# A change to a kernel

A Trainium2 kernel in raw Bass for eight cores. Each change is traced through the code before it is run; then its result is given, and at the end why.

## The inputs

From the reference program:

~~~python
kernel_name = 'mk_decoder_postln_d1_seqx_r8_706d42'
~~~

The reference program's inputs, by name, type and shape, before any split over the cores:

~~~text
x: float32 [4, 256, 256]
ctx_1024: float32 [4, 256, 128]
L0_attn_Wq: float32 [2048, 256]
L0_attn_Wk: float32 [1024, 256]
L0_attn_Wv: float32 [1024, 256]
L0_attn_Wo: float32 [256, 2048]
L0_attn_q_norm_w: float32 [128]
L0_attn_k_norm_w: float32 [128]
L0_xattn_in_proj_w: float32 [256, 128]
L0_xattn_conv_w: float32 [256, 1, 4]
L0_xattn_conv_b: float32 [256]
L0_xattn_x_proj_w: float32 [40, 256]
L0_xattn_dt_proj_w: float32 [256, 8]
L0_xattn_dt_proj_b: float32 [256]
L0_xattn_A_log: float32 [256, 16]
L0_xattn_D: float32 [256]
L0_ffn_c_fc: float32 [256, 1024]
L0_ffn_c_proj: float32 [256, 1024]
~~~

## The kernel

This version passes the check below. Parts that the changes do not touch are left out, as marked.

~~~python
import concourse.bass as bass
from concourse import mybir
from contextlib import ExitStack
B, L, HID = 4, 256, 256
P = 128
CORES = 8
HEADS, KV_HEADS, HD = 16, 8, 128
REP = HEADS // KV_HEADS
CTX = 128
DI, NS, RANK, TAPS = 256, 16, 8, 4
FF = 1024
LT = L // P
HC = HID // P
DC = DI // P
# ... lines 15 to 17 left out
STEPS = KV_HEADS
PAD = TAPS - 1
OWN = L // (CORES // B)
SN = NS * DC // STEPS
QUARTERS = NS // SN
CHUNKS = QUARTERS * DC
# ... lines 24 to 26 left out
ROUND = 1.5 * 2.0 ** 23
MASKED = -1e30
PART_SCALE = 1024.0
RING = 4
WARM_UP = (30, 2)
# ... lines 32 to 39 stand in the diff
def decoder_layer(nc, x, xT, ctxT, params, dt_projT, w_qkvT, w_oT, c_fc, c_projT, out):
    f32, f32r, bf16, f16 = mybir.dt.float32, mybir.dt.float32r, mybir.dt.bfloat16, mybir.dt.float16
    ALU = mybir.AluOpType
    ACT = mybir.ActivationFunctionType
    AX = mybir.AxisListType
    ctx = ExitStack()
    with ctx:
        def sb(name, shape, dt=f32):
            return ctx.enter_context(nc.sbuf_tensor(name, shape, dt))
        def sem(name):
            return ctx.enter_context(nc.semaphore(name))
        x_sb = sb("x_sb", [P, LT, HID])
        xT_sb = sb("xT_sb", [P, HC, L])
        ctx_sb = sb("ctx_sb", [P, PAD + L])
        par = sb("par", [P, PARAM_WIDTH])
        dtw_sb = sb("dtw_sb", [BC + RANK, DI])
# ... lines 56 to 66 stand in the diff
                        for r, c in ((0, HC), (RING // 2, FC))]
        at, par_of = 0, {}
# ... lines 69 to 74 left out
        xp_sb = par_of["x_projT"].rearrange("p (c n) -> p c n", c=DC)
        alog_sb = par_of["a_log"]
# ... lines 77 to 83 stand in the diff
        flag_ident = sb("flag_ident", [P, LT, P], bf16)
        eps_rms = sb("eps_rms", [P, 1])
        eps_ln = sb("eps_ln", [P, 1])
        wqk = sb("wqk", [P, 1])
# ... lines 88 to 92 left out
        du = sb("du", [P, DC, L])
        softplus = sb("softplus", [P, 4, DC, L])
        sp_e, sp_w, sp_l, sp_n = [softplus[:, k] for k in range(4)]
        expA = sb("expA", [P, DC * NS])
        A = sb("A", [P, DC, NS])
# ... lines 98 to 104 stand in the diff
        y_sum = sb("y_sum", [P, DC, OWN])
        y = sb("y", [P, DC, OWN])
# ... lines 107 to 109 left out
        lnr = sb("lnr", [P, 2, LT * (REP + 1)])
# ... lines 111 to 117 stand in the diff
        probs = sb("probs", [P, 2, LT, REP, L])
        pT = sb("pT", [P, LT, REP * L])
        attnT = sb("attnT", [P, HEADS - len(SPLIT_HEADS), L])
        attn_parts = [sb(f"attn_{part}", [P, len(SPLIT_HEADS), L], f32r) for part in ("high", "low")]
        taps = probs[:, 0].rearrange("p t j l -> p (t j) l")
# ... lines 123 to 126 left out
        x2p = sb("x2p", [P, 1, HID])
        x2 = sb("x2", [P, 1, HID])
        parts = sb("parts", [P, 2, HC, OWN], f16)
        rounded16 = [softplus[:, 2 * k:2 * k + 2].rearrange("p k c l -> p (k c l)") for k in range(2)]
# ... lines 131 to 137 stand in the diff
        x3 = sb("x3", [P, 1, HID])
# ... lines 139 to 144 left out
        winv = sb("winv", [P, 2])
# ... lines 146 to 151 left out
        xinv = sb("xinv", [P, 1])
# ... lines 153 to 158 stand in the diff
        c_dram = nc.dram_tensor("c_scratch", [NS, OWN], f32, kind="Internal").ap()
# ... lines 160 to 163 left out
        x_in = sem("x_in")
        w_in = [sem(f"w{g}_in") for g in range(KV_HEADS)]
        wo_in = sem("wo_in")
# ... lines 167 to 173 left out
        const_ready = sem("const_ready")
        flag_ready = sem("flag_ready")
        eps_ready = sem("eps_ready")
        wqk_ready = sem("wqk_ready")
# ... lines 178 to 199 left out
        A_ready = sem("A_ready")
# ... lines 201 to 206 stand in the diff
        y_summed = [sem(f"y{i}_summed") for i in range(DC)]
        y_ready = sem("y_ready")
        proj_done = sem("proj_done")
        qkv_ready = [sem(f"qkv{t}_ready") for t in range(LT)]
        x_split = sem("x_split")
# ... lines 212 to 218 stand in the diff
        ln_ready = sem("ln_ready")
        rinv_ready = sem("rinv_ready")
        k_norm_ready = sem("k_norm_ready")
        qkT_done = sem("qkT_done")
        qT_ready = sem("qT_ready")
        kT_ready = sem("kT_ready")
        scores_done = sem("scores_done")
        mx_ready = sem("mx_ready")
        nbias_ready = sem("nbias_ready")
        exp_done = sem("exp_done")
        rsinv_ready = sem("rsinv_ready")
# ... lines 230 to 233 left out
        last_exp = sem("last_exp")
        last_rsinv = sem("last_rsinv")
        last_normed = sem("last_normed")
# ... lines 237 to 239 left out
        pv_done = sem("pv_done")
# ... lines 241 to 243 left out
        attn_ready = sem("attn_ready")
# ... lines 245 to 249 left out
        winv_ready = sem("winv_ready")
        up_scale_ready = sem("up_scale_ready")
        factor_ready = sem("factor_ready")
        w_scaled = [sem(f"w{k + 1}_scaled") for k in range(2)]
# ... lines 254 to 284 left out
        def place_of(head):
            if head in SPLIT_HEADS:
                return head - SPLIT_HEADS.start
            return head if head < SPLIT_HEADS.start else head - len(SPLIT_HEADS)
        def probsT(s, c):
            return PB[:, 0, :] if s + 1 == STEPS and c == 0 else PD[:, c, :]
        def input_of(eng, k):
# ... lines 292 to 300 stand in the diff
            eng.tensor_tensor(y_acc[:, i, 0:half], y_acc[:, i, 0:half], y_acc[:, i, half:], ALU.add)\
                .then_inc(y_paired[i], 1)
            eng.wait_ge(y_paired[i], 1)
            eng.tensor_tensor(y_sum[:, i], y_acc[:, i, 0], y_acc[:, i, 1], ALU.add).then_inc(y_summed[i], 1)
        def weights_split(eng, g):
            if g == WHOLE:
                eng.wait_ge(first_split, 2)
            else:
                eng.wait_ge(w_split, g - WHOLE)
        def weights_read(eng, g):
            if g in SPLIT:
                weights_split(eng, g)
            else:
                eng.wait_ge(proj_done, (g + 1) * LT)
        def reach(eng, s, value):
            if value > 0:
                eng.wait_ge(s, value)
        block = ctx.enter_context(nc.Block())
        @block.sync
        def _(sp):
# ... lines 321 to 336 left out
            for q in range(QUARTERS):
                rows = slice(q * SN, (q + 1) * SN)
# ... lines 339 to 350 left out
        def _(pool):
# ... lines 352 to 367 left out
            def split_weights(g):
                pool.wait_ge(w_in[g], 16)
                if g >= WHOLE + 2:
                    pool.wait_ge(proj_done, (g - 1) * LT)
# ... lines 372 to 374 left out
                nc.gpsimd.tensor_tensor(w_parts[1][:, g % 2], w_sb[:, g % RING], w_parts[0][:, g % 2].bitcast(f32),
                                        ALU.subtract).then_inc(w_split, 1)
            for g in range(WHOLE + 1, 4):
                split_weights(g)
            def normalize(s):
                pool.wait_ge(rsinv_ready, s + 1)
# ... lines 381 to 386 left out
            def add_y(k):
                if k >= DC:
                    pool.wait_ge(prod_ready, k + 1)
                    reach(pool, y_added, k - 2 * DC + 1)
                    nc.gpsimd.tensor_tensor(y_acc[:, k % DC], y_acc[:, k % DC], prod[:, k % 2], ALU.add)\
                        .then_inc(y_added, 1)
            def round_weights(k):
                w, r = ((fc_sb, w1r), (pr_sb, w2q))[k]
                if k == 0:
                    pool.wait_ge(winv_ready, 1)
                    nc.gpsimd.tensor_scalar(w, w, winv[:, 0:1], ROUND, ALU.mult, ALU.add).then_inc(w_scaled[0], 1)
                pool.wait_ge(w_scaled[k], 1)
# ... lines 399 to 409 stand in the diff
                    last = nc.gpsimd.tensor_tensor(wo_low[k], whole, wo_high[:, k].bitcast(f32), ALU.subtract)
                last.then_inc(wo_split, 1)
            for s in range(STEPS - 1):
                for k in CHUNKS_AT[s - 1] if s >= 1 else []:
                    add_y(k)
# ... lines 415 to 429 stand in the diff
        @block.scalar
        def _(act):
            nc.scalar.preload_act_table_set("natural_log_exp_and_others")
            def take_qkv(s):
                reach(act, pv_done, s - 2)
                act.wait_ge(proj_done, s * LT + 1)
                nc.scalar.activation(qkv[:, s % 3, 0], PA[:, 0, :], ACT.Copy).then_inc(qkv_ready[0], 1)
# ... lines 437 to 443 left out
            def inverse_norms(s):
# ... lines 445 to 449 left out
                nc.scalar.activation(rinv[:, s % 2], lnr[:, s % 2], ACT.Exp, scale=-0.5).then_inc(rinv_ready, 1)
            def norm(s):
                take_qkv(s)
                for t in range(LT):
                    squares(s, t)
                inverse_norms(s)
# ... lines 456 to 461 stand in the diff
            def exponentials(s):
                if s + 1 < STEPS:
                    act.wait_ge(nbias_ready, s + 1)
                reach(act, pT_done, s - 1)
                for t in range(LT):
                    if s + 1 == STEPS:
                        act.wait_ge(last_nbias, t + 1)
                    for j in range(REP):
                        k = t * REP + j
                        r = t * (REP + 1) + j
                        last = nc.scalar.activation(probs[:, s % 2, t, j], PC[:, t, j * L:(j + 1) * L], ACT.Exp,
                                                    bias=nbias[:, s % 2, k:k + 1], scale=rinv[:, s % 2, r:r + 1],
                                                    accum_out=rowsum[:, s % 2, k:k + 1])
                    if s + 1 == STEPS:
                        last.then_inc(last_exp, 1)
                if s + 1 < STEPS:
                    last.then_inc(exp_done, 1)
            def decay(k, states=range(SN)):
                q, i = k // DC, k % DC
                act.wait_ge(dt_ready, i + 1)
                act.wait_ge(A_ready, 1)
                act.wait_ge(dA_free, k + 1)
                for n in states:
                    last = nc.scalar.activation(dA[:, k % 2, n, 1:], dt[:, i, 1:], ACT.Exp,
                                                scale=A[:, i, q * SN + n:q * SN + n + 1])
                if states[-1] + 1 == SN:
                    last.then_inc(dA_ready, 1)
            def sum_magnitudes(k):
                act.wait_ge(ffn_in[k], 16)
                weights_read(act, SPLIT.stop - 1)
                weights_read(act, STEPS - 1)
                w, q = ((fc_sb, w1q), (pr_sb, w2q))[k]
                nc.scalar.activation(q, w, ACT.Abs, accum_out=asum[:, k:k + 1]).then_inc(abs_ready, 1)
# ... lines 495 to 498 left out
            for k in range(TAPS):
                bias = cb_sb[:, 1:2] if k == 0 else 0.0
                nc.scalar.activation(taps[:, k], PC[:, 1, k:k + L], ACT.Identity, bias=bias,
                                     scale=cw_sb[:, 1, k:k + 1]).then_inc(tap_ready, 1)
# ... lines 503 to 514 left out
            for i in range(DC):
                act.wait_ge(silu_abs, i + 1)
                nc.scalar.activation(sig[:, i], sig[:, i], ACT.Exp, scale=-1.0).then_inc(silu_exp, 1)
            take_qT(0)
            for i in range(DC):
                act.wait_ge(silu_exp, i + 1)
                nc.scalar.activation(sig[:, i], sig[:, i], ACT.Ln, bias=1.0).then_inc(silu_ln, 1)
# ... lines 522 to 537 left out
            for i in range(DC):
                steps = PD[:, 1, i * L:(i + 1) * L]
                nc.scalar.activation(sp_n[:, i], steps, ACT.Abs, bias=dtb_sb[:, i:i + 1]).then_inc(sp_abs, 1)
                nc.scalar.activation(dt[:, i], steps, ACT.Relu, bias=dtb_sb[:, i:i + 1]).then_inc(sp_relu, 1)
            squares(2, 0)
            squares(2, 1)
# ... lines 544 to 551 stand in the diff
                if s == 3:
                    decay(1)
                take_pT(s - 1)
                if s == 1:
# ... lines 556 to 580 stand in the diff
                    .then_inc(lnv_ready[k], 1)
                act.wait_ge(lnv_ready[k], 1)
                nc.scalar.activation(rstd[:, k, 0:tiles], lnv[:, k, 0:tiles], ACT.Exp, scale=-0.5)\
# ... lines 584 to 586 left out
            nc.scalar.activation(gate, x1[:, :, 0:OWN], ACT.Exp, scale=-1.0).then_inc(gate_exp, 1)
            act.wait_ge(gate_exp, 1)
# ... lines 589 to 594 stand in the diff
                                 scale=PART_SCALE).then_inc(part1_ready, 1)
# ... lines 596 to 605 left out
            nc.scalar.activation(act_qT[:, 0:FC // 2].rearrange("p c n -> p (c n)"),
                                 PA[:, 1, :].bitcast(bf16)[:, 0:FF // 2], ACT.Copy).then_inc(act_qT_ready[0], 1)
            rstd_of(2, 1)
        @block.vector
        def _(dve):
# ... lines 611 to 614 left out
            def take_qkv(s):
                reach(dve, pv_done, s - 2)
                dve.wait_ge(proj_done, (s + 1) * LT)
                nc.vector.tensor_copy(qkv[:, s % 3, 1], PA[:, 1, :]).then_inc(qkv_ready[1], 1)
            dve.wait_ge(par_in, 16)
            nc.vector.scalar_tensor_tensor(wqk[:, :], par_of["q_norm"], SCALE, par_of["k_norm"], ALU.mult, ALU.mult)\
                .then_inc(wqk_ready, 1)
            dve.wait_ge(x_split, 1)
            nc.vector.tensor_tensor(xT_parts[1][:, :, :], xT_sb[:, :, :], xT_parts[0][:, :, :].bitcast(f32),
                                    ALU.subtract).then_inc(x_split, 1)
            dve.wait_ge(in_done, DC)
            for k in range(TAPS):
# ... lines 627 to 630 left out
                else:
                    dve.wait_ge(tap_added, k)
                    nc.vector.scalar_tensor_tensor(conv[:, 0], src, cw_sb[:, 0, k:k + 1], conv[:, 0],
                                                   ALU.mult, ALU.add).then_inc(tap_added, 1)
            dve.wait_ge(first_split, 1)
            nc.vector.tensor_tensor(w_parts[1][:, WHOLE % 2], w_sb[:, WHOLE], w_parts[0][:, WHOLE % 2].bitcast(f32),
                                    ALU.subtract).then_inc(first_split, 1)
# ... lines 638 to 644 left out
            def take_k(s):
                dve.wait_ge(rinv_ready, s + 1)
                for t in range(LT):
                    r = t * (REP + 1) + REP
                    k = qkv[:, s % 3, t, REP * HD:(REP + 1) * HD]
                    last = nc.vector.tensor_scalar(k, k, rinv[:, s % 2, r:r + 1], None, ALU.mult)
                last.then_inc(k_norm_ready, 1)
            def take_kT(s):
                dve.wait_ge(qkT_done, s + 1)
                dve.wait_ge(wqk_ready, 1)
                nc.vector.tensor_scalar(kT[:, :], PB[:, 1, 0:L], wqk[:, 0:1], None, ALU.mult).then_inc(kT_ready, 1)
            def row_max(s):
                if s + 1 == STEPS:
                    for t in range(LT):
                        rows = slice(t * REP, (t + 1) * REP)
                        dve.wait_ge(last_scores, t + 1)
                        nc.vector.tensor_reduce(mx[:, rows], PC[:, t, :].rearrange("p (j k) -> p j k", j=REP), AX.X,
                                                ALU.max).then_inc(last_max, 1)
                        dve.wait_ge(last_max, t + 1)
                        nc.vector.scalar_tensor_tensor(nbias[:, s % 2, rows], mx[:, rows], -1.0,
                                                       rinv[:, s % 2, t * (REP + 1):t * (REP + 1) + REP],
# ... lines 666 to 687 stand in the diff
            def take_attn(s):
                dve.wait_ge(pv_done, s + 1)
                attended = PD[:, 0, :].rearrange("p (j l) -> p j l", j=REP)
                first = place_of(s * REP)
                heads = slice(first, first + REP)
                if s * REP not in SPLIT_HEADS:
                    nc.vector.tensor_copy(attnT[:, heads], attended).then_inc(attn_ready, 1)
                else:
                    nc.vector.tensor_copy(attn_parts[0][:, heads], attended).then_inc(attn_high, 1)
                    dve.wait_ge(attn_high, first // REP + 1)
                    nc.vector.tensor_tensor(attn_parts[1][:, heads], attended, attn_parts[0][:, heads].bitcast(f32),
# ... lines 699 to 709 stand in the diff
                dve.wait_ge(dA_free, k + 3)
                reach(dve, y_added, k - DC - 1)
                dst = y_acc[:, i] if k < DC else prod[:, k % 2]
                nc.vector.tensor_tensor(dst, st[:, :, L - OWN:], c_all[:, q * SN:(q + 1) * SN], ALU.mult)\
                    .then_inc(prod_ready, 1)
# ... lines 715 to 719 left out
            def silu():
                for i in range(DC):
                    dve.wait_ge(sig_ready, i + 1)
                    nc.vector.tensor_tensor(u[:, i], conv[:, i], sig[:, i], ALU.mult).then_inc(u_ready, 1)
            def take_xdbl():
                dve.wait_ge(xdbl_done, 1)
                nc.vector.tensor_copy(xdbl[:, :], PD[0:BC + RANK, 0, 0:L]).then_inc(xdbl_ready, 1)
            def softplus_lost():
                dve.wait_ge(sp_exp, 1)
                nc.vector.tensor_scalar(sp_w, sp_e, 1.0, -1.0, ALU.add, ALU.add).then_inc(sp_w1, 1)
                dve.wait_ge(sp_w1, 1)
                nc.vector.tensor_tensor(sp_n, sp_e, sp_w, ALU.subtract).then_inc(sp_lost, 1)
                dve.wait_ge(sp_lost, 1)
                dve.wait_ge(sp_relu, DC)
                nc.vector.tensor_tensor(dt[:, :, :], dt[:, :, :], sp_n, ALU.add).then_inc(sp_rest, 1)
# ... lines 735 to 738 left out
            def softplus_sum():
                dve.wait_ge(sp_rest, 1)
                dve.wait_ge(sp_gate, 1)
                for i in range(DC):
                    nc.vector.tensor_tensor(dt[:, i], dt[:, i], sp_l[:, i], ALU.add).then_inc(dt_ready, 1)
            def dt_times_u():
                for i in range(DC):
                    dve.wait_ge(dt_ready, i + 1)
                    nc.vector.scalar_tensor_tensor(du[:, i, 0:L - OWN], dt[:, i, 0:L - OWN], flags[:, 0:1],
                                                   u[:, i, 0:L - OWN], ALU.mult, ALU.mult).then_inc(du_ready, 1)
                    nc.vector.tensor_tensor(du[:, i, L - OWN:], dt[:, i, L - OWN:], u[:, i, L - OWN:], ALU.mult)\
                        .then_inc(du_ready, 1)
            def magnitude_of(k):
                dve.wait_ge(abs_summed, k + 1)
                nc.vector.tensor_scalar(wscale[:, k:k + 1], PC[:, k, 0:1], 1.0 / (HID * FF), Q_EPS,
                                        ALU.mult, ALU.max).then_inc(wscale_ready, 1)
                dve.wait_ge(wscale_ready, k + 1)
                nc.vector.reciprocal(winv[:, k:k + 1], wscale[:, k:k + 1]).then_inc(winv_ready, 1)
                if k == 0:
                    nc.vector.tensor_scalar(up_scale[:, :], wscale[:, 0:1], 1.0 / PART_SCALE, None, ALU.mult)\
                        .then_inc(up_scale_ready, 1)
                    dve.wait_ge(up_scale_ready, 1)
                    nc.vector.tensor_scalar(up_root[:, :], up_scale[:, :], LEVELS ** 0.5, None, ALU.mult)\
                        .then_inc(factor_ready, 1)
                else:
                    nc.vector.tensor_scalar(down_c[:, :], wscale[:, 1:2], 1.0 / LEVELS, None, ALU.mult)\
                        .then_inc(factor_ready, 1)
# ... lines 766 to 770 left out
            take_qkv(1)
            take_kT(0)
            silu_exponent()
            silu()
# ... lines 775 to 787 stand in the diff
                else:
                    take_pT(s - 1)
                if s == 1:
# ... lines 791 to 819 stand in the diff
                    softplus_log()
                    take_qkv(s + 2)
                    softplus_sum()
# ... lines 823 to 844 stand in the diff
                nc.vector.bn_stats(stats[:, k, t], src[:, t]).then_inc(stats_ready[k], 1)
                dve.wait_ge(stats_ready[k], t + 1)
                nc.vector.bn_aggr(mv[:, k, t], stats[:, k, t]).then_inc(mv_ready[k], 1)
            def apply(k, t, src, dst, columns):
                return nc.vector.tensor_scalar(dst[:, t, columns], src[:, t, columns], mv[:, k, t, 0:1],
                                               rstd[:, k, t:t + 1], ALU.subtract, ALU.mult)
            x1p = PA[:, :, 0:HID]
# ... lines 852 to 857 stand in the diff
                apply(0, t, x1p, x1, slice(0, OWN)).then_inc(xn_ready[0], 1)
            apply(0, 0, x1p, x1, slice(OWN, HID)).then_inc(xn_ready[0], 1)
            dve.wait_ge(xn_ready[0], LT)
            dve.wait_ge(y_ready, DC)
            nc.vector.tensor_tensor(xy, x1[:, :, 0:OWN], y[:, :, :], ALU.mult).then_inc(xy_ready, 1)
            dve.wait_ge(xy_ready, 1)
            dve.wait_ge(gate_ready, 1)
            nc.vector.tensor_tensor(gated[:, :, :], xy, gate, ALU.mult).then_inc(gated_ready, 1)
            dve.wait_ge(xn_ready[0], LT + 1)
            dve.wait_ge(gT_done, 1)
            nc.vector.tensor_tensor(x2p[:, 0], PB[:, 0, 0:HID], x1[:, 0], ALU.add).then_inc(xp_ready[1], 1)
# ... lines 869 to 872 left out
            apply(1, 0, x2p, x2, slice(0, HID)).then_inc(xn_ready[1], 1)
            dve.wait_ge(part1_ready, 1)
            nc.vector.scalar_tensor_tensor(parts[:, 1], PB[:, 1, 0:HID].rearrange("p (c n) -> p c n", c=HC),
                                           PART_SCALE, parts[:, 0], ALU.mult, ALU.subtract).then_inc(part2_ready, 1)
# ... lines 877 to 885 left out
            nc.vector.tensor_scalar(xmax[:, :], hs[:, :], hs[:, :], Q_EPS, ALU.mult, ALU.max).then_inc(xmax_ready, 1)
            dve.wait_ge(xmax_ready, 1)
            nc.vector.reciprocal(xinv[:, :], xmax[:, :]).then_inc(xinv_ready, 1)
# ... lines 889 to 899 left out
            nc.vector.tensor_copy(act_qT[:, FC // 2:].rearrange("p c n -> p (c n)"),
                                  PB[:, 0, :].bitcast(bf16)[:, 0:FF // 2]).then_inc(act_qT_ready[1], 1)
# ... lines 902 to 909 left out
            apply(2, 0, x3p, x3, slice(0, HID)).then_inc(xn_ready[2], 1)
        @block.tensor
        def _(pe):
# ... lines 913 to 915 left out
            def project(s, t):
                reach(pe, qkv_ready[t], s)
                tokens = slice(t * P, (t + 1) * P)
                if s not in SPLIT:
                    pe.wait_ge(w_in[s], 16)
                    for c in range(HC):
                        last = nc.tensor.matmul(PA[:, t, :], xT_sb[:, c, tokens], w_sb[:, s % RING, c],
                                                start=(c == 0), stop=(c == HC - 1))
                else:
                    pe.wait_ge(x_split, 2)
                    weights_split(pe, s)
                    pairs = [(c, i, j) for c in range(HC) for i, j in ((0, 0), (0, 1), (1, 0))]
                    for n, (c, i, j) in enumerate(pairs):
                        last = nc.tensor.matmul(PA[:, t, :], xT_parts[i][:, c, tokens], w_parts[j][:, s % 2, c],
                                                start=(n == 0), stop=(n == len(pairs) - 1))
                last.then_inc(proj_done, 1)
            def transpose_qk(s):
# ... lines 933 to 938 stand in the diff
                        last = nc.tensor.transpose(dst[:, t * P:(t + 1) * P], qkv[:, s % 3, t, j * HD:(j + 1) * HD],
                                                   ident[:, :])
                last.then_inc(qkT_done, 1)
            def scores(s):
                pe.wait_ge(qT_ready, s + 1)
                pe.wait_ge(kT_ready, s + 1)
                reach(pe, exp_done, s)
                for t in range(LT):
                    for j in range(REP):
                        nc.tensor.matmul(PC[:, t, j * L:(j + 1) * L], qT[:, j * L + t * P:j * L + (t + 1) * P],
                                         kT[:, :], start=True, stop=False)
                        last = nc.tensor.matmul(PC[:, t, j * L + t * P:j * L + (t + 1) * P], flag_ident[:, t],
                                                mask16[:, :], start=False, stop=True)
                    if s + 1 == STEPS:
                        last.then_inc(last_scores, 1)
                if s + 1 < STEPS:
                    last.then_inc(scores_done, 1)
            def transpose_probs(s):
                if s + 1 < STEPS:
                    pe.wait_ge(normed, s + 1)
                else:
                    pe.wait_ge(last_normed, LT * REP)
# ... lines 961 to 971 left out
            def attend(s):
                pe.wait_ge(pT_half0, s + 1)
                pe.wait_ge(pT_half1, s + 1)
                if s + 1 == STEPS:
                    pe.wait_ge(attn_ready, s)
                    for j in range(REP):
                        for c in range(LT):
                            last = nc.tensor.matmul(PD[:, j, 0:L], qkv[:, s % 3, c, (REP + 1) * HD:],
                                                    pT[:, c, j * L:(j + 1) * L], start=(c == 0), stop=(c == LT - 1))
                        last.then_inc(last_pv, 1)
                    return
                for c in range(LT):
                    last = nc.tensor.matmul(PD[:, 0, :], qkv[:, s % 3, c, (REP + 1) * HD:], pT[:, c],
                                            start=(c == 0), stop=(c == LT - 1))
# ... lines 986 to 993 stand in the diff
                        pe.wait_ge(last_attn, h - (HEADS - REP) + 1)
                    for t in range(LT):
                        tokens = slice(t * P, (t + 1) * P)
                        k = place_of(h)
                        if h not in SPLIT_HEADS:
                            products = [(attnT[:, k, tokens], wo_sb[:, h])]
                        else:
                            pe.wait_ge(wo_split, k // REP + 1)
# ... lines 1002 to 1008 stand in the diff
            def low_rank():
                for i in range(DC):
                    pe.wait_ge(u_ready, i + 1)
                    last = nc.tensor.matmul(PD[0:BC + RANK, 0, 0:L], xp_sb[:, i], u[:, i],
                                            start=(i == 0), stop=(i == DC - 1))
                last.then_inc(xdbl_done, 1)
# ... lines 1015 to 1033 left out
            project(1, 1)
            pe.wait_ge(const_ready, 3)
            pe.wait_ge(flag_ready, LT)
            transpose_qk(0)
# ... lines 1038 to 1071 stand in the diff
                    .then_inc(abs_summed, 1)
# ... lines 1073 to 1086 stand in the diff
                last = nc.tensor.transpose(PB[:, 0, i * P:(i + 1) * P], gated[:, i], ident[:, :])
            last.then_inc(gT_done, 1)
# ... lines 1089 to 1156 left out
    for core in range(CORES):
# ... lines 1158 to 1160 left out
        before = max(0, -start)
# ... lines 1162 to 1173 left out
    for core in range(CORES):
# ... lines 1175 to 1177 left out
~~~

## The check

Each version is built for the chip and then run in the instruction-level simulator with its race detector on. The run must end, and the outputs must be finite and agree with the reference within bounds. A version can fail by a data race, a semaphore race, a deadlock, NaN or inf, wrong values, a read of memory that it has not written, or a refusal by the build. The simulator fills memory that was never written with NaN and refuses most reads of bytes that still belong to an earlier tile.

## Change 1, to the kernel above

~~~diff
--- before.py
+++ after.py
@@ -32,8 +32,10 @@
 FILL = (70, 40, 10, 40)
 WHOLE = 1
 SPLIT = range(WHOLE, 5)
-SPLIT_HEADS = range(4, 14)
-CHUNKS_AT = [[], [], [0], [1], [2], [3], [4, 5], [6]]
+SPLIT_HEADS = range(4, 12)
+PAIRS_AT = [[], [], [], [0], [1, 2], [3], []]
+CHUNKS_AT = [[], [], [0], [1], [2], [3]]
+LATE = 6
 PARAMS = (("in_projT", DI), ("conv_w", DC * TAPS), ("conv_b", DC), ("x_projT", DC * (BC + RANK)), ("dt_b", DC),
           ("d_skip", DC), ("a_log", DC * NS), ("q_norm", 1), ("k_norm", 1), ("half_flags", 2))
 PARAM_WIDTH = sum(w for _, w in PARAMS)
@@ -56,11 +58,10 @@
         w_sb = sb("w_sb", [P, RING, HC, GW])
         w_parts = [sb(f"w_{part}", [P, 2, HC, GW], f32r) for part in ("high", "low")]
         xT_parts = [sb(f"xT_{part}", [P, HC, L], f32r) for part in ("high", "low")]
-        x_parts = [m[:, :, :] for m in xT_parts]
         wo_sb = sb("wo_sb", [P, HEADS, HID])
         wo_high = sb("wo_high", [P, len(SPLIT_HEADS), HID], f32r)
         lows = [m.rearrange("p c n -> p (c n)").rearrange("p (h n) -> p h n", n=HID)
-                for m in (w_parts[0][:, 0], w_parts[1][:, 0], w_parts[0][:, 1])]
+                for m in (w_parts[0][:, 0], w_parts[1][:, 0])]
         low_heads = HC * GW // HID
         wo_low = [lows[k // low_heads][:, k % low_heads] for k in range(len(SPLIT_HEADS))]
         fc_sb, pr_sb = [w_sb[:, r:r + RING // 2].rearrange("p r c n -> p (r c n)").rearrange("p (c n) -> p c n", c=c)
@@ -77,7 +78,6 @@
         flags = par_of["half_flags"]
         ident = sb("ident", [P, P])
         ones = sb("ones", [P, P])
-        ident_r = sb("ident_r", [P, P], f32r)
         ident16 = sb("ident16", [P, P], bf16)
         warm = sb("warm", [P, P], bf16)
         mask16 = sb("mask16", [P, P], bf16)
@@ -98,7 +98,7 @@
         b_all = sb("b_all", [P, NS, L])
         c_all = sb("c_all", [P, NS, OWN])
         dA = sb("dA", [P, 2, SN, L])
-        dBu = sb("dBu", [P, SN, L])
+        dBu = sb("dBu", [P, 2, SN, L])
         st = sb("st", [P, SN, L])
         prod = sb("prod", [P, 2, SN, OWN])
         y_acc = sb("y_acc", [P, DC, SN, OWN])
@@ -111,7 +111,6 @@
         rinv = sb("rinv", [P, 2, LT * (REP + 1)])
         qT = sb("qT", [P, REP * L])
         kT = sb("kT", [P, L])
-        mx = sb("mx", [P, LT * REP])
         nbias = sb("nbias", [P, 2, LT * REP])
         rowsum = sb("rowsum", [P, 2, LT * REP])
         rsinv = sb("rsinv", [P, 2, LT * REP])
@@ -131,7 +130,7 @@
         w1r, w1q = [rounded16[0].bitcast(d).rearrange("p (c n) -> p c n", c=HC) for d in (bf16, f16)]
         w2q = rounded16[1].bitcast(bf16).rearrange("p (c n) -> p c n", c=FC)
         act_sq = st[:, :, :].rearrange("p n l -> p (n l)")
-        dBu16 = dBu[:, :, :].rearrange("p n l -> p (n l)").bitcast(bf16)
+        dBu16 = dBu[:, 0].rearrange("p n l -> p (n l)").bitcast(bf16)
         act_q = dBu16[:, 0:FF]
         act_qT = dBu16[:, FF:2 * FF].rearrange("p (c n) -> p c n", c=FC)
         x3p = sb("x3p", [P, 1, HID])
@@ -153,6 +152,7 @@
         o_mul = sb("o_mul", [P, 1])
         PA = ctx.enter_context(nc.psum_tensor("PA", [P, 2, 512], f32))
         PB = ctx.enter_context(nc.psum_tensor("PB", [P, 2, 512], f32))
+        mx = PB[:, 1, L:L + LT * REP]
         PC = ctx.enter_context(nc.psum_tensor("PC", [P, 2, 512], f32))
         PD = ctx.enter_context(nc.psum_tensor("PD", [P, 2, 512], f32))
         b_dram = nc.dram_tensor("b_scratch", [NS, L], f32, kind="Internal").ap()
@@ -201,6 +201,7 @@
         dA_free = sem("dA_free")
         dA_ready = sem("dA_ready")
         dBu_ready = sem("dBu_ready")
+        late_dBu_ready = sem("late_dBu_ready")
         prod_ready = sem("prod_ready")
         y_added = sem("y_added")
         y_paired = [sem(f"y{i}_paired") for i in range(DC)]
@@ -212,7 +213,6 @@
         w_high = sem("w_high")
         w_split = sem("w_split")
         first_split = sem("first_split")
-        residual_split = sem("residual_split")
         tap_ready = sem("tap_ready")
         half_conv = sem("half_conv")
         ssq_ready = sem("ssq_ready")
@@ -292,9 +292,10 @@
             q, i = k // DC, k % DC
             eng.wait_ge(bc_loaded[q], 32)
             eng.wait_ge(du_ready, (i + 1) * 2)
-            eng.wait_ge(dA_free, k + 2)
-            eng.tensor_tensor(dBu[:, :, :], du[:, i].unsqueeze(1).to_broadcast([P, SN, L]),
-                              b_all[:, q * SN:(q + 1) * SN], ALU.mult).then_inc(dBu_ready, 1)
+            eng.wait_ge(dA_free, k + 1)
+            eng.tensor_tensor(dBu[:, k % 2], du[:, i].unsqueeze(1).to_broadcast([P, SN, L]),
+                              b_all[:, q * SN:(q + 1) * SN], ALU.mult)\
+                .then_inc(dBu_ready if k < LATE else late_dBu_ready, 1)
         def sum_states(eng, i):
             eng.wait_ge(y_added, CHUNKS - DC - (DC - 1 - i))
             half = SN // 2
@@ -399,11 +400,10 @@
                 nc.gpsimd.tensor_scalar(r, w, 1.0, -ROUND, ALU.mult, ALU.add).then_inc(w_rounded, 1)
             def split_out_weights(pair):
                 pool.wait_ge(wo_in, 16)
-                last_use = STEPS if pair * REP >= 2 * low_heads else STEPS - 1
                 for k in range(pair * REP, (pair + 1) * REP):
                     whole = wo_sb[:, SPLIT_HEADS.start + k]
                     nc.gpsimd.tensor_scalar(wo_high[:, k], whole, 1.0, 1.0, ALU.mult, ALU.mult).then_inc(wo_cut, 1)
-                pool.wait_ge(proj_done, last_use * LT)
+                pool.wait_ge(proj_done, SPLIT.stop * LT)
                 for k in range(pair * REP, (pair + 1) * REP):
                     whole = wo_sb[:, SPLIT_HEADS.start + k]
                     pool.wait_ge(wo_cut, k + 1)
@@ -415,15 +415,14 @@
                 normalize(s)
                 if s + 4 in SPLIT:
                     split_weights(s + 4)
-                elif s + 4 >= STEPS:
-                    for pair in range((s + 4 - STEPS) * 2, min((s + 5 - STEPS) * 2, len(SPLIT_HEADS) // REP)):
-                        split_out_weights(pair)
-            input_of(pool, CHUNKS - 2)
-            add_y(CHUNKS - 4)
-            add_y(CHUNKS - 3)
-            input_of(pool, CHUNKS - 1)
-            add_y(CHUNKS - 2)
-            add_y(CHUNKS - 1)
+                for pair in PAIRS_AT[s]:
+                    split_out_weights(pair)
+            input_of(pool, LATE)
+            add_y(4)
+            add_y(5)
+            input_of(pool, LATE + 1)
+            add_y(LATE)
+            add_y(LATE + 1)
             sum_states(pool, 1)
             for k in range(2):
                 round_weights(k)
@@ -456,6 +455,24 @@
             def take_qT(s):
                 act.wait_ge(qkT_done, s + 1)
                 nc.scalar.activation(qT[:, :], PB[:, 0, :], ACT.Copy).then_inc(qT_ready, 1)
+            def take_last_kT():
+                act.wait_ge(wqk_ready, 1)
+                act.wait_ge(qkT_done, STEPS)
+                nc.scalar.activation(kT[:, :], PB[:, 1, 0:L], ACT.Copy, scale=wqk[:, 0:1]).then_inc(kT_ready, 1)
+            def normalize_last():
+                for t in range(LT):
+                    act.wait_ge(last_rsinv, t + 1)
+                    for j in range(REP):
+                        k = t * REP + j
+                        p = probs[:, (STEPS - 1) % 2, t, j]
+                        nc.scalar.activation(p, p, ACT.Copy, scale=rsinv[:, (STEPS - 1) % 2, k:k + 1])\
+                            .then_inc(last_normed, 1)
+            def take_late_attn():
+                s = STEPS - 2
+                first = place_of(s * REP)
+                act.wait_ge(pv_done, s + 1)
+                nc.scalar.activation(attnT[:, first:first + REP], PD[:, 0, :].rearrange("p (j l) -> p j l", j=REP),
+                                     ACT.Copy).then_inc(attn_ready, 1)
             def take_pT(s):
                 act.wait_ge(pT_done, s + 1)
                 nc.scalar.activation(pT[:, 0], probsT(s, 0), ACT.Copy).then_inc(pT_half0, 1)
@@ -544,8 +561,8 @@
             inverse_norms(2)
             act.wait_ge(sp_abs, DC)
             nc.scalar.activation(sp_e, sp_n, ACT.Exp, scale=-1.0).then_inc(sp_exp, 1)
-            for s in range(1, STEPS):
-                if 1 < s < STEPS - 1:
+            for s in range(1, STEPS - 1):
+                if s > 1:
                     norm(s + 1)
                 if s == 2:
                     decay(0, range(SN // 2))
@@ -556,25 +573,29 @@
                     act.wait_ge(sp_exp, 1)
                     nc.scalar.activation(sp_l, sp_e, ACT.Ln, bias=1.0).then_inc(sp_ln, 1)
                 exponentials(s)
-                if s + 1 < STEPS:
-                    take_qT(s + 1)
+                take_qT(s + 1)
                 if s == 2:
                     decay(0, range(SN // 2, SN))
-                if s == STEPS - 2:
-                    decay(CHUNKS - 2)
-                    sum_magnitudes(0)
-                elif 3 <= s < STEPS - 2:
+                if 3 <= s < STEPS - 3:
                     for k in CHUNKS_AT[s + 1]:
                         decay(k)
-            decay(CHUNKS - 1)
-            sum_magnitudes(1)
+                if s == STEPS - 3:
+                    decay(4)
+                    decay(5)
+            take_last_kT()
+            sum_magnitudes(0)
+            exponentials(STEPS - 1)
+            take_pT(STEPS - 2)
+            normalize_last()
+            take_late_attn()
             take_pT(STEPS - 1)
+            decay(LATE)
             for j in range(REP):
                 act.wait_ge(last_pv, j + 1)
                 nc.scalar.activation(attnT[:, place_of(HEADS - REP + j)], PD[:, j, 0:L], ACT.Copy)\
                     .then_inc(last_attn, 1)
-            act.wait_ge(winv_ready, 2)
-            nc.scalar.activation(pr_sb, pr_sb, ACT.Copy, bias=ROUND, scale=winv[:, 1:2]).then_inc(w_scaled[1], 1)
+            decay(LATE + 1)
+            sum_magnitudes(1)
             def rstd_of(k, tiles):
                 act.wait_ge(mv_ready[k], tiles)
                 nc.scalar.activation(lnv[:, k, 0:tiles], mv[:, k, 0:tiles, 1], ACT.Ln, bias=eps_ln[:, :])\
@@ -589,6 +610,8 @@
             nc.scalar.activation(gate, gate, ACT.Ln, bias=1.0).then_inc(gate_ln, 1)
             act.wait_ge(gate_ln, 1)
             nc.scalar.activation(gate, gate, ACT.Exp, scale=-1.0).then_inc(gate_ready, 1)
+            act.wait_ge(winv_ready, 2)
+            nc.scalar.activation(pr_sb, pr_sb, ACT.Copy, bias=ROUND, scale=winv[:, 1:2]).then_inc(w_scaled[1], 1)
             rstd_of(1, 1)
             act.wait_ge(x2T_done, 1)
             nc.scalar.activation(parts[:, 0], PB[:, 1, 0:HID].rearrange("p (c n) -> p c n", c=HC), ACT.Copy,
@@ -666,22 +689,13 @@
                                                        ALU.mult, ALU.mult).then_inc(last_nbias, 1)
                     return
                 dve.wait_ge(scores_done, s + 1)
-                nc.vector.tensor_reduce(mx[:, :], PC[:, :, :].rearrange("p t (j k) -> p (t j) k", j=REP), AX.X,
+                nc.vector.tensor_reduce(mx, PC[:, :, :].rearrange("p t (j k) -> p (t j) k", j=REP), AX.X,
                                         ALU.max).then_inc(mx_ready, 1)
                 dve.wait_ge(mx_ready, s + 1)
                 nc.vector.scalar_tensor_tensor(
-                    nbias[:, s % 2].rearrange("p (t j) -> p t j", t=LT), mx[:, :].rearrange("p (t j) -> p t j", t=LT),
+                    nbias[:, s % 2].rearrange("p (t j) -> p t j", t=LT), mx.rearrange("p (t j) -> p t j", t=LT),
                     -1.0, rinv[:, s % 2].rearrange("p (t j) -> p t j", t=LT)[:, :, 0:REP], ALU.mult, ALU.mult)\
                     .then_inc(nbias_ready, 1)
-            def split_residual():
-                dve.wait_ge(const_ready, 3)
-                nc.vector.tensor_copy(ident_r[:, :], ident[:, :]).then_inc(residual_split, 1)
-                dve.wait_ge(x_in, 16)
-                dve.wait_ge(proj_done, STEPS * LT)
-                nc.vector.tensor_copy(x_parts[0], x_sb[:, :, :]).then_inc(residual_split, 1)
-                dve.wait_ge(residual_split, 2)
-                nc.vector.tensor_tensor(x_parts[1], x_sb[:, :, :], x_parts[0].bitcast(f32), ALU.subtract)\
-                    .then_inc(residual_split, 1)
             def take_pT(s):
                 dve.wait_ge(pT_done, s + 1)
                 nc.vector.tensor_copy(pT[:, 1], probsT(s, 1)).then_inc(pT_half1, 1)
@@ -699,11 +713,14 @@
                                             ALU.subtract).then_inc(attn_ready, 1)
             def scan(k):
                 reach(dve, prod_ready, k)
-                dve.wait_ge(dBu_ready, k + 1)
+                if k < LATE:
+                    dve.wait_ge(dBu_ready, k + 1)
+                else:
+                    dve.wait_ge(late_dBu_ready, k - LATE + 1)
                 dve.wait_ge(dA_ready, k + 1)
                 nc.vector.tensor_tensor_scan(st[:, :, :].rearrange("p n l -> p (n l)"),
                                              dA[:, k % 2].rearrange("p n l -> p (n l)"),
-                                             dBu[:, :, :].rearrange("p n l -> p (n l)"), 0.0, ALU.mult, ALU.add)\
+                                             dBu[:, k % 2].rearrange("p n l -> p (n l)"), 0.0, ALU.mult, ALU.add)\
                     .then_inc(dA_free, 1)
             def output_of(k):
                 q, i = k // DC, k % DC
@@ -775,13 +792,18 @@
             dve.wait_ge(expA_ready, 1)
             nc.vector.tensor_scalar(A[:, :, :].rearrange("p c n -> p (c n)"), expA[:, :], -1.0, None, ALU.mult)\
                 .then_inc(A_ready, 1)
-            for s in range(STEPS):
-                if s == 1 or 4 <= s < STEPS - 1:
+            def invert_sums(s):
+                dve.wait_ge(exp_done, s + 1)
+                nc.vector.reciprocal(rsinv[:, s % 2], rowsum[:, s % 2]).then_inc(rsinv_ready, 1)
+            def invert_last_sums(t):
+                s, rows = STEPS - 1, slice(t * REP, (t + 1) * REP)
+                dve.wait_ge(last_exp, t + 1)
+                nc.vector.reciprocal(rsinv[:, s % 2, rows], rowsum[:, s % 2, rows]).then_inc(last_rsinv, 1)
+            for s in range(STEPS - 2):
+                if s == 1 or s >= 4:
                     take_qkv(s + 1)
                 row_max(s)
-                if s == STEPS - 2:
-                    split_residual()
-                if 0 < s < STEPS - 1:
+                if s > 0:
                     take_k(s + 1)
                 if s == 0:
                     take_xdbl()
@@ -791,29 +813,14 @@
                     softplus_lost()
                 if s == 2:
                     dt_times_u()
-                if 2 <= s < STEPS - 1:
+                if s >= 2:
                     input_of(dve, CHUNKS_AT[s][0])
-                if s >= STEPS - 2:
-                    scan(CHUNKS_AT[s][0])
-                if s + 1 < STEPS:
-                    take_kT(s + 1)
+                take_kT(s + 1)
                 if s == 0:
                     nc.vector.tensor_copy(qT[:, :], PB[:, 0, :]).then_inc(qT_ready, 1)
-                if 2 < s < STEPS - 2:
+                if s > 2:
                     scan(CHUNKS_AT[s][0])
-                if s + 1 < STEPS:
-                    dve.wait_ge(exp_done, s + 1)
-                    nc.vector.reciprocal(rsinv[:, s % 2], rowsum[:, s % 2]).then_inc(rsinv_ready, 1)
-                else:
-                    for t in range(LT):
-                        rows = slice(t * REP, (t + 1) * REP)
-                        dve.wait_ge(last_exp, t + 1)
-                        nc.vector.reciprocal(rsinv[:, s % 2, rows], rowsum[:, s % 2, rows]).then_inc(last_rsinv, 1)
-                        dve.wait_ge(last_rsinv, t + 1)
-                        for j in range(REP):
-                            nc.vector.tensor_scalar(probs[:, s % 2, t, j], probs[:, s % 2, t, j],
-                                                    rsinv[:, s % 2, t * REP + j:t * REP + j + 1], None, ALU.mult)\
-                                .then_inc(last_normed, 1)
+                invert_sums(s)
                 if s >= 1:
                     take_attn(s - 1)
                 if s == 1:
@@ -823,22 +830,33 @@
                 if s == 2:
                     take_qkv(s + 2)
                     scan(CHUNKS_AT[s][0])
-                if 2 <= s < STEPS - 1:
+                if s >= 2:
                     output_of(CHUNKS_AT[s][0])
-                for k in CHUNKS_AT[s][1:]:
-                    input_of(dve, k)
-                    scan(k)
-                    output_of(k)
+            take_qkv(STEPS - 1)
+            row_max(STEPS - 2)
+            take_k(STEPS - 1)
+            take_pT(STEPS - 3)
+            input_of(dve, 4)
+            scan(4)
+            invert_sums(STEPS - 2)
+            take_attn(STEPS - 3)
+            row_max(STEPS - 1)
+            output_of(4)
+            invert_last_sums(0)
+            take_pT(STEPS - 2)
+            invert_last_sums(1)
+            input_of(dve, 5)
+            scan(5)
             take_pT(STEPS - 1)
-            output_of(CHUNKS - 2)
-            scan(CHUNKS - 1)
-            output_of(CHUNKS - 1)
+            output_of(5)
+            scan(LATE)
+            output_of(LATE)
+            scan(LATE + 1)
+            output_of(LATE + 1)
             def state_output(i):
                 dve.wait_ge(y_summed[i], 1)
                 nc.vector.scalar_tensor_tensor(y[:, i], u[:, i, L - OWN:], d_sb[:, i:i + 1], y_sum[:, i],
                                                ALU.mult, ALU.add).then_inc(y_ready, 1)
-            for k in range(2):
-                magnitude_of(k)
             sum_states(dve, 0)
             state_output(0)
             def moments(k, t, src):
@@ -852,6 +870,8 @@
             for t in range(LT):
                 dve.wait_ge(wo_done, t + 1)
                 moments(0, t, x1p)
+            for k in range(2):
+                magnitude_of(k)
             state_output(1)
             dve.wait_ge(rstd_ready[0], 1)
             for t in range(LT):
@@ -933,6 +953,7 @@
                 for t in range(LT):
                     pe.wait_ge(qkv_ready[t], s + 1)
                 pe.wait_ge(k_norm_ready, s + 1)
+                reach(pe, nbias_ready, s)
                 for j in range(REP + 1):
                     dst = PB[:, 0, j * L:(j + 1) * L] if j < REP else PB[:, 1, 0:L]
                     for t in range(LT):
@@ -986,8 +1007,11 @@
                 last.then_inc(pv_done, 1)
             def out_project(first, end):
                 if first == 0:
+                    pe.wait_ge(wo_in, 16)
+                    pe.wait_ge(x_in, 16)
                     for t in range(LT):
                         pe.wait_ge(qkv_ready[t], STEPS)
+                        nc.tensor.matmul(PA[:, t, 0:HID], ident[:, :], x_sb[:, t], start=True, stop=False)
                 pe.wait_ge(attn_ready, min((end - 1) // REP + 1, STEPS - 1))
                 for h in range(first, end):
                     if h >= HEADS - REP:
@@ -1002,7 +1026,7 @@
                             high, low = [part[:, k, tokens] for part in attn_parts]
                             products = [(high, wo_high[:, k]), (high, wo_low[k]), (low, wo_high[:, k])]
                         for n, (attended, weights) in enumerate(products):
-                            last = nc.tensor.matmul(PA[:, t, 0:HID], attended, weights, start=(h == 0 and n == 0),
+                            last = nc.tensor.matmul(PA[:, t, 0:HID], attended, weights, start=False,
                                                     stop=(h == HEADS - 1))
                         if h + 1 == HEADS:
                             last.then_inc(wo_done, 1)
@@ -1038,34 +1062,40 @@
             pe.wait_ge(tap_ready, TAPS)
             pe.wait_ge(tap_added, TAPS)
             project(2, 0)
-            for s in range(STEPS):
+            for s in range(STEPS - 2):
                 scores(s)
                 if s == 1:
                     project(s + 2, 0)
                 if s >= 1:
                     transpose_probs(s - 1)
-                if s + 2 < STEPS:
-                    if s > 1:
-                        project(s + 2, 0)
-                    if s == 0:
-                        low_rank()
-                        project(s + 2, 1)
-                elif s + 1 < STEPS:
-                    pe.wait_ge(wo_in, 16)
-                    out_project(0, 4)
-                if s + 1 < STEPS:
-                    transpose_qk(s + 1)
-                else:
-                    out_project(8, 12)
+                if s > 1:
+                    project(s + 2, 0)
+                if s == 0:
+                    low_rank()
+                    project(s + 2, 1)
+                transpose_qk(s + 1)
                 if s >= 1:
                     attend(s - 1)
                 if s == 0:
                     time_steps()
-                elif s + 2 < STEPS:
+                else:
                     project(s + 2, 1)
-                elif s + 1 < STEPS:
-                    out_project(4, 8)
+            scores(STEPS - 2)
+            transpose_probs(STEPS - 3)
+            out_project(0, 2)
+            transpose_qk(STEPS - 1)
+            attend(STEPS - 3)
+            out_project(2, 4)
+            scores(STEPS - 1)
+            out_project(4, 6)
+            transpose_probs(STEPS - 2)
+            out_project(6, 8)
+            attend(STEPS - 2)
+            out_project(8, 12)
             transpose_probs(STEPS - 1)
+            out_project(12, 14)
+            attend(STEPS - 1)
+            out_project(14, HEADS)
             def total_magnitude(k):
                 pe.wait_ge(abs_ready, k + 1)
                 nc.tensor.matmul(PC[:, k, 0:1], ones[:, :], asum[:, k:k + 1], start=True, stop=True)\
@@ -1073,14 +1103,6 @@
             pe.wait_ge(ones_ready, 1)
             for k in range(2):
                 total_magnitude(k)
-            pe.wait_ge(residual_split, 3)
-            for t in range(LT):
-                for part in x_parts:
-                    nc.tensor.matmul(PA[:, t, 0:HID], ident_r[:, :], part[:, t], start=False, stop=False)
-            out_project(12, 13)
-            attend(STEPS - 1)
-            out_project(13, 14)
-            out_project(14, HEADS)
             keep_warm(FILL[0])
             pe.wait_ge(gated_ready, 1)
             for i in range(DC):
~~~

### Trace

1. Hunks in order.
- Constants: `SPLIT_HEADS` 10 → 8 heads, new `PAIRS_AT`, shorter `CHUNKS_AT`, `LATE = 6`.
- `x_parts`, `ident_r` and `residual_split` go; `wo_low` uses two `lows`.
- `dBu` gets two slots, `dBu16` uses slot 0; `mx` moves to PSUM `PB[:, 1, L:L+4]`.
- `late_dBu_ready` is added; `input_of` waits `dA_free` k+1.
- Pool: pairs at s=3..5; chunks 6 and 7 as late inputs.
- ACT: `take_last_kT`, `normalize_last`, `take_late_attn`; decays and the `pr_sb` scaling move.
- DVE: loop to `STEPS - 2`, then an unrolled tail; `magnitude_of` moves.
- PE: wait on `nbias_ready`, residual by an fp32 identity matmul into PA, unrolled tail.

2. Head indices and space. `place_of`: heads 0–3 → 0–3, 4–11 → 0–7 of the parts, 12–15 → 4–7 of `attnT`, which now has 8 heads. All fit. SBUF bytes per partition: `dBu` +4096, `attnT` +2048, `wo_high` −2048, `attn_parts` −4096, `ident_r` −512, `mx` −16. The net is −528. `dBu16` is 1024 fp32 = 2048 bf16, exactly `act_q` plus `act_qT`.

3. `wo_low` over `w_parts[.][:, 0]`. Eight heads need two areas if four heads fit in each; GW's line is left out, but the old code needed three areas for ten heads. Could Pool overwrite live weights? Slot 0 holds groups 2 and 4. `pool.wait_ge(proj_done, SPLIT.stop * LT)` is 10, and PE increments in the order of groups 0..4, two each. Group 4 is finished at 10. Pairs 0..3 run in order, and PE waits `wo_split` 1..4 with `k // REP + 1`. Closed.

4. `dBu` slots. `output_of(k)` waits `dA_free` k+3 for scan(k), so two increments precede scan 0. `input_of(k)` at k+1 means scan(k−2), the previous reader of slot k%2. For k=6: 7, scan(4); for k=7: 8, scan(5). `decay(k)` uses the same value for `dA`. The semaphores are split by engine: DVE gives `dBu_ready` 1..6, Pool gives `late_dBu_ready` 1..2, and scan(6) and scan(7) wait 1 and 2. No value can be met by the other engine.

5. Chunk order. DVE inputs 0..3 come at s=2..5, then 4 and 5. ACT decays: 0 in halves, 1 at s=3, 2 and 3 after s=3 and s=4, 4 and 5 at s=5, then 6, 7. scan(k) waits `prod_ready` k, which guards the single `st`. `output_of(7)` waits `y_added` 4, meaning add_y(5); Pool does that after `input_of(6)`, which needs only scan(4). Then `input_of(7)` needs scan(5), already issued. `sum_states` waits 5 and 6, reached by add_y(6) and add_y(7). No cycle.

6. `mx` in bank PB[1]. Operands: `tensor_reduce` reads PC and writes fp32 PSUM; the next instruction takes `mx` from PSUM and `rinv` from SBUF, one PSUM tensor input, which the Trainium skill's PSUM page permits. That page also makes any two engines in one bank and quadrant a collision, so disjoint columns do not help. Can PE transpose keys into PB[1] while DVE touches `mx`? `reach(pe, nbias_ready, s)` makes transpose_qk(s) wait for row_max(s−1), including its read; at s=7 the value is 7. In the other direction, row_max(s) waits scores(s), which waits the key copy of s. For the last step ACT reads PB[1] in `take_last_kT`; row_max(6) is finished because that copy waits `qkT_done` 8, and row_max(7) waits `last_scores`, behind `kT_ready` 8. transpose_probs(7) writes PB[0], another bank. Closed on the printed lines; the outputs of `squares` and `keep_warm` are left out.

7. Semaphores now incremented by two engines. `kT_ready`: DVE gives 1..7, ACT the eighth. ACT waits `qkT_done` 8; PE transposes step 7 after scores(6), which waited `kT_ready` 7. That also frees the `kT` bytes. `attn_ready`: DVE gives s=0..5, ACT gives s=6 after `pv_done` 7. Could ACT's increment stand in for DVE's sixth? attend(6) follows transpose_probs(6), which overwrites `PD[:, 0]`, the bank `take_attn(5)` reads; its guard stands in lines 961–971, left out. Even without it, attend(6) waits `pT_half1` 7, which DVE gives in take_pT(6), issued after take_attn(5), row_max(7) and invert_last_sums(0) with their cross-engine waits. ACT's increment is therefore seventh.

8. PE tail against DVE and ACT. scores(6) needs `qT_ready` 7, `kT_ready` 7, `exp_done` 6: all from s=5. out_project(0,2) needs `qkv_ready` 8: ACT norm(7), DVE take_qkv(7). transpose_qk(7) needs take_k(7) and row_max(6), both before DVE's take_pT(5). attend(5) needs both pT halves. scores(7) needs ACT's exponentials(6), take_qT(7), take_last_kT. DVE row_max(7) follows take_attn(5), which needs attend(5), earlier on PE.
ACT then runs sum_magnitudes(0), needing `ffn_in[0]` and `proj_done` 16, and exponentials(7). transpose_probs(6) needs Pool normalize(6), fed by invert_sums(6). take_pT(6) on DVE follows invert_last_sums(0), needing `last_exp` 1, which ACT gives before its own take_pT(6). normalize_last needs `last_rsinv` 2, which DVE gives before input_of(5). transpose_probs(7) needs `last_normed` 4: 2 × 2 increments. attend(7) needs `attn_ready` 7 from take_late_attn. Every wait points backward.

9. Buffers in the tail. exponentials(7) rewrites probs slot 1 after `pT_done` 6, so probs(5) was read. normalize_last scales in place on ACT after a round trip through `last_exp` and `last_rsinv`. take_pT(7) follows `pT_done` 8, behind attend(6) on PE. attend(7) writes PD[0] after `attn_ready` 7 and PD[1] after `pT_half1` 8. `Copy` with a `[P, 1]` scale already occurs in the `pr_sb` line.

10. Residual in PA. `nc.tensor.matmul(PA[:, t, 0:HID], ident[:, :], x_sb[:, t], start=True, stop=False)` gives x exactly where the sum should begin; heads then use `start=False`. Each t has its own bank. PA is free by `qkv_ready[t]` 8, x by `x_in` 16, `ident` by the earlier `const_ready` 3. No other group starts in these banks in between. Heads 12 and 13 now use fp32 operands instead of split parts.

11. Magnitudes. PE computes both after out_project(14, HEADS); `abs_ready` 2 follows ACT's decay(7), whose scan(5) precedes DVE's take_pT(7). DVE's magnitude_of follows the moments and does not block rstd_of(0). ACT's `pr_sb` scaling now waits `winv_ready` 2 after the gate; Pool's round_weights(1) waits `w_scaled[1]`. PC was last read by exponentials(7), which precede the transposes. Closed. Removed names could survive only in left-out lines; none printed uses them.

12. Forecast: no printed line yields a fault. The riskiest access is `mx` inside the bank that PE transposes keys into, closed by `reach(pe, nbias_ready, s)`. The remaining risk is the left-out scratch targets. The version should pass.

Verdict before the run: it passes the check (chance of passing: 86 in 100).

### Result

The version passed the check. It also gave the right result on a Trainium2 chip.

## Why change 1 passed

A near version failed with a data race:

~~~text
PsumBankConflict: PSUM bank conflict (core 0): PE WRITE(PB) and the earlier DVE READ(PB) both use PSUM bank 3, partitions 0-31, and nothing orders them: the earlier instruction is DVE instruction #26 and engine PE is only synchronized with DVE instructions through #23.
[cut]
~~~

From that version to this one:

~~~diff
--- before.py
+++ after.py
@@ -954,4 +954,5 @@
                     pe.wait_ge(qkv_ready[t], s + 1)
                 pe.wait_ge(k_norm_ready, s + 1)
+                reach(pe, nbias_ready, s)
                 for j in range(REP + 1):
                     dst = PB[:, 0, j * L:(j + 1) * L] if j < REP else PB[:, 1, 0:L]
~~~

The weakest place is `mx`, moved from SBUF to `PB[:, 1, L:L + LT * REP]`. That is the bank into which `transpose_qk` writes the keys, `PB[:, 1, 0:L]`. The columns are disjoint, but the rule, which both the message and the Trainium skill's PSUM page support, is that two engines must not touch one bank in the same quadrant unordered.

`reach(pe, nbias_ready, s)` makes `transpose_qk(s)` wait for the instruction of `row_max(s-1)` that reads `mx`. In the other direction, `row_max(s)` waits for the scores, which need `kT_ready`, behind the key transpose.

The near version lacks only that line. Its message names a PE write and a DVE read of PB in bank 3, which is PB's second bank if PA holds banks 0 and 1. PE was ordered only through DVE instruction #23, and the read is #26. Likely this is the `nbias` read of `row_max(0)` against `transpose_qk(1)`: from s=1 on, `take_k(s + 1)` follows `row_max(s)` on the same DVE queue and gives `k_norm_ready`, which PE awaits. The message does not name the step, and what gives `k_norm_ready` for step 1 is left out.

The trace in hindsight. The forecast was right. Step 6 decided it: it asked whether PE could write PB[1] while DVE uses `mx`, and closed that with `reach(pe, nbias_ready, s)`, the one line the near version lacks. The net of −528 bytes, `proj_done` 10, the `dA_free` values 7 and 8, `y_added` 4, 5 and 6, and `last_normed` 4 recount correctly. Step 3 leans on the unprinted GW, step 4 on two unprinted `dA_free` increments, step 6 on the unseen targets of `squares` and `keep_warm`, and step 7 names a guard in left-out lines. The pass settles those doubts for the checker, and the chip run gave the right result.

To carry over. When a small statistic is moved from SBUF into spare columns of a PSUM bank that another engine writes, check that the writer waits for the last read of the statistic, in the first iteration too, because disjoint columns do not separate the engines.
